# A change to a kernel

A Trainium2 kernel in raw Bass. Each change is traced through the code before it is run; then its result is given, and at the end why.

## The inputs

From the reference program:

~~~python
kernel_name = 'mk_flamingo_gated_d4_seqx_r8_118cc3'
~~~

The reference program's inputs, by name, type and shape:

~~~text
x: float32 [32, 64, 128]
ctx_768: float32 [32, 64, 96]
g_xattn: float32 [4]
g_ffn: float32 [4]
L0_xattn_W_d2v: float32 [128, 96]
L0_xattn_b_d2v: float32 [128]
L0_xattn_W_img: float32 [128, 128]
L0_xattn_b_img: float32 [128]
L0_xattn_W_txt: float32 [128, 128]
L0_xattn_b_txt: float32 [128]
L0_xattn_W_att0: float32 [64, 128]
L0_xattn_b_att0: float32 [64]
L0_xattn_W_att1: float32 [64, 128]
L0_xattn_b_att1: float32 [64]
L0_xattn_W_f1: float32 [512, 256]
L0_xattn_b_f1: float32 [512]
L0_xattn_W_f2: float32 [128, 512]
L0_xattn_b_f2: float32 [128]
L0_ffn_w_gate: float32 [384, 128]
L0_ffn_w_up: float32 [384, 128]
L0_ffn_w_down: float32 [128, 384]
L1_xattn_W_Q: float32 [128, 128]
L1_xattn_W_K: float32 [96, 128]
L1_xattn_W_V: float32 [96, 128]
L1_xattn_W_O: float32 [128, 128]
L1_xattn_ln_lat_g: float32 [128]
L1_xattn_ln_lat_b: float32 [128]
L1_xattn_ln_in_g: float32 [96]
L1_xattn_ln_in_b: float32 [96]
L1_ffn_switch_w: float32 [128, 8]
L1_ffn_switch_b: float32 [8]
L1_ffn_w1: float32 [8, 128, 512]
L1_ffn_b1: float32 [8, 512]
L1_ffn_w2: float32 [8, 512, 128]
L1_ffn_b2: float32 [8, 128]
L2_xattn_Wq: float32 [128, 128]
L2_xattn_bq: float32 [128]
L2_xattn_Wk: float32 [96, 128]
L2_xattn_bk: float32 [128]
L2_xattn_Wv: float32 [96, 128]
L2_xattn_bv: float32 [128]
L2_xattn_Wo: float32 [128, 128]
L2_xattn_bo: float32 [128]
L2_ffn_ln1_g: float32 [128]
L2_ffn_ln1_b: float32 [128]
L2_ffn_attn_w: float32 [128, 128]
L2_ffn_ln2_g: float32 [128]
L2_ffn_ln2_b: float32 [128]
L2_ffn_gate_w: float32 [8, 128]
L2_ffn_gate_proj: float32 [8, 512, 128]
L2_ffn_up_proj: float32 [8, 512, 128]
L2_ffn_down_proj: float32 [8, 128, 512]
L3_xattn_Wq: float32 [128, 1024]
L3_xattn_Wk: float32 [96, 1024]
L3_xattn_Wv: float32 [96, 1024]
L3_xattn_Wo: float32 [1024, 128]
L3_xattn_bo: float32 [128]
L3_ffn_gate_w: float32 [128, 8]
L3_ffn_gate_b: float32 [8]
L3_ffn_w1: float32 [8, 128, 512]
L3_ffn_b1: float32 [8, 512]
L3_ffn_w2: float32 [8, 512, 128]
L3_ffn_b2: float32 [8, 128]
~~~

## The kernel

This version passes the check below. Parts that the changes do not touch are left out, as marked.

~~~python
from contextlib import ExitStack
import numpy as np
import concourse.bass as bass
from concourse import mybir
F32 = mybir.dt.float32
BF16 = mybir.dt.bfloat16
I32 = mybir.dt.int32
U32 = mybir.dt.uint32
F16 = mybir.dt.float16
ALU = mybir.AluOpType
ACT = mybir.ActivationFunctionType
AX = mybir.AxisListType
RED = bass.bass_isa.ReduceOp
P = 128
B, S, D, C = 32, 64, 128, 96
T = B * S
NT = T // P
NG = B // 4
GT = 4 * S
CH = 512
NC = T // CH
E = 8
F = 512
NF = F // P
I0 = 384
NI = I0 // P
BLK = 32
EPS = 1e-5
TABLE = 14080
ARENA = TABLE + 3 * E * F
MAGIC = 1.5 * 2.0 ** 23
TOPK = {1: 1, 2: 2, 3: 2}
ST = {l: TOPK[l] * NT for l in TOPK}
TQ = {l: ST[l] + E - 1 for l in TOPK}
NQ = {l: -(-TQ[l] // 4) * 4 for l in TOPK}
SB = {l: sum(ST[m] for m in TOPK if m < l) for l in TOPK}
QB = {l: sum(TQ[m] for m in TOPK if m < l) for l in TOPK}
HMM = {1: 1, 2: 2, 3: 1}
HB = {l: sum(TQ[m] * HMM[m] for m in TOPK if m < l) for l in TOPK}
KB = {l: sum(TOPK[m] for m in TOPK if m < l) for l in TOPK}
GB = {l: NG * (l - 1) for l in TOPK}
UB = {l: 4 * GB[l] for l in TOPK}
WE = {1: 2 * F + D + NF, 2: 3 * F, 3: 2 * F + D + NF}
WS = {1: F + D + NF, 2: 2 * F, 3: F + D + NF}
NORMS = {1: 5, 2: 8, 3: 10}
NQM = max(NQ.values())
SECOND = T
XS = 8
RING = 16
AHEAD = 20
def loads_at(l, p):
    have = lambda n: min(ST[l], 1 + n + (min(n, 8) // 2))
    return range(have(p), have(p + 1))
UNITS = 4
LAYERS = 4
class Own:
    def __init__(self, eng, sem, default):
        self.eng, self.sem, self.default = eng, sem, default
        self.base, self.n, self.pending = {}, {}, []
    def __call__(self, ins, name=None, by=1):
        name = name or self.default
        ins.then_inc(self.sem(name), by)
        self.add(name, by)
        return ins
    def add(self, name, by):
        self.n[name] = self.n.get(name, 0) + by
        if name not in self.pending:
            self.pending.append(name)
    def wait(self):
        for name in self.pending:
            self.eng.wait_ge(self.sem(name), self.base.get(name, 0) + self.n[name])
        self.pending = []
    def enter(self, i, steps):
        self.outer, self.steps = dict(self.n), steps
        for name, k in steps.items():
            self.base[name] = self.n.get(name, 0) + i * k
            self.n[name] = 0
    def leave(self, turns):
        for name, k in self.steps.items():
            assert self.n[name] == k, (name, self.n[name], k)
            self.n[name] = self.outer.get(name, 0) + turns * k
        self.base, self.pending = {}, list(self.steps)
def flamingo_kernel(nc, a, out, last=2 * LAYERS):
    ctx = ExitStack()
    with ctx:
        def sb(name, shape, dt=F32):
            return ctx.enter_context(nc.sbuf_tensor(name, shape, dt))
        sems = {}
        def sem(name):
            if name not in sems:
                sems[name] = ctx.enter_context(nc.semaphore(name))
            return sems[name]
        ps = ctx.enter_context(nc.psum_tensor("ps", [P, 8, CH], F32))
# ... lines 94 to 99 left out
        before = sb("before", [P, P], BF16)
# ... lines 101 to 104 left out
        no_magic16 = sb("no_magic16", [P, 1])
        ramp_i = sb("ramp_i", [P, P], I32)
        ramp = sb("ramp", [P, P], F16)
        token_i = sb("token_i", [P, NT], I32)
        token = sb("token", [P, 2, NT], F16)
        row_mark_i = sb("row_mark_i", [P, 1], I32)
        row_mark = sb("row_mark", [P, 1])
        tile_i = sb("tile_i", [1, max(NQ.values())], I32)
        rank = sb("rank", [P, E])
        x = sb("x", [P, NT, D])
# ... lines 115 to 125 left out
        def view(lo, n, p=P):
            return arena[0:p, lo:lo + n]
# ... lines 128 to 151 left out
        WIN = {1: P, 2: P, 3: 1024}
        HEADS = {1: 8, 2: 16, 3: 16}
# ... lines 154 to 171 left out
        oh2 = sb("oh2", [P, NT, E])
        ohb = sb("ohb", [P, NT * E], BF16)
        tmpe = sb("tmpe", [P, NT, E])
        tiles_a = sb("tiles_a", [P, 2 * E])
        tiles_b = sb("tiles_b", [P, 2 * E])
        firstrow = sb("firstrow", [P, E])
        rowf = sb("rowf", [P, 2, NT])
        tile_f32 = sb("tile_f32", [P, 2, NT])
        tile_of = sb("tile_of", [P, 2, NT], F16)
        place_of = sb("place_of", [P, 2, NT], F16)
        slot_of = sb("slot_of", [P, NQM])
        second = sb("second", [P, NQM])
        source = sb("source", [P, NQM])
        row_in = sb("row_in", [P, NQM], U32)
        row_out = sb("row_out", [P, NQM], U32)
        opens = sb("opens", [P, E])
        experts_open = sb("experts_open", [P, max(TQ.values())])
        tile_before = sb("tile_before", [P, max(TQ.values())])
        bounds = sb("bounds", [P, 2, max(TQ.values())])
        in_pass = sb("in_pass", [P, max(TQ.values())])
        tile_at = sb("tile_at", [1, max(NQ.values())], I32)
        slot_at = sb("slot_at", [1, max(NQ.values())], I32)
        expert_of = sb("expert_of", [1, max(NQ.values())], I32)
        idle = sb("idle", [P, 32])
        v1 = sb("v1", [P, NT])
        v2 = sb("v2", [P, NT])
        v3 = sb("v3", [P, NT])
        rows_x = nc.dram_tensor("rows_x", (SECOND, D), F32, kind="Internal").ap()
        rows_y = nc.dram_tensor("rows_y", (SECOND + T, D), F32, kind="Internal").ap()
        loads = {}
        N_PAR = {}
        block = ctx.enter_context(nc.Block())
        def table(l):
            return view(TABLE, E * WE[l]).rearrange("p (e n) -> p e n", e=E)
        hT = view(0, 1024).rearrange("p (u f t) -> p u f t", u=2, f=NF)
        sg = view(1024, 1024).rearrange("p (u t) -> p u t", u=2)
        xq = view(6144, XS * D).rearrange("p (s d) -> p s d", s=XS)
        xqT = view(7168, RING * P).rearrange("p (u t) -> p u t", u=RING)
        wst = view(2048, 4 * 2 * F).rearrange("p (s n) -> p s n", s=4)
        yq = view(9216, max(ST.values()) * D).rearrange("p (s d) -> p s d", d=D)
        reached = view(13312, max(TQ.values()) * E).rearrange("p (q e) -> p q e", e=E)
        bounded = view(13696, max(TQ.values()) * E).rearrange("p (q e) -> p q e", e=E)
        place_hot = view(8960, 2 * NT * P // 2).bitcast(F16).rearrange("p (k j r) -> p k j r", k=2, j=NT)
        tile_hot = view(11008, 2 * NT * NQM // 2).bitcast(F16)
# ... lines 216 to 219 left out
        def _(sp):
            def load(dst, src, s):
                loads[s.name] = loads.get(s.name, 0) + 1
                sp.dma_start(dst, src, allow_slow_non_contiguous=True).then_inc(s, 16)
# ... lines 224 to 229 left out
            def col(v):
                return v.rearrange("(p o) -> p o", o=1)
# ... lines 232 to 258 left out
            load(bqk[:, 1:2], col(a["L2_xattn_bk"]), r)
            row = lambda v: v.rearrange("(o n) -> o n", o=1)
            load(bv2[:, :], col(a["L2_xattn_bv"]), r)
            load(rows[:, 0, :], row(a["L2_xattn_bo"]), r)
# ... lines 263 to 270 left out
            for l in (1, 2, 3):
# ... lines 272 to 276 left out
                else:
                    sp.wait_ge(sem("y_mm"), QB[l])
                if l == 2:
                    for i, nm in enumerate(("gate_proj", "up_proj")):
# ... lines 281 to 295 left out
                sp.dma_start(rows_x[0:T, :].rearrange("(j p) d -> p j d", p=P), xh[:, :, :]).then_inc(sem("x_stored"), 16)
                sp.wait_ge(sem("y_scattered"), 16 * (SB[l] + ST[l]))
                for n in range(4):
                    for k in range(TOPK[l]):
# ... lines 300 to 329 left out
        SHARE = 1344
        NSUB = {1: 2, 2: 4}
# ... lines 332 to 362 left out
        SCALE = {0: 128.0 ** -0.5, 1: 0.25, 2: 8.0 ** -0.5, 3: 0.125}
        CLAMP = 10000.0 / SCALE[2]
        SQRTS = {"one": 1, "two": 2, "both": 2}
        norms = []
        plan = [("one", "ctx"), ("one", "x")]
        if last >= 2: plan += [("one", "x")]
        if last >= 3: plan += [("two", "x")]
        if last >= 4: plan += [("one", "x")]
        if last >= 5: plan += [("one", "x")]
        if last >= 6: plan += [("both", "x"), ("one", "h")]
        if last >= 7: plan += [("one", "x")]
        if last >= 8: plan += [("one", "x")]
        sq_before = [sum(SQRTS[k] for k, _ in plan[:i]) for i in range(len(plan) + 1)]
        @block.gpsimd
        def _(g):
            own = Own(g, sem, "gp_own")
            own(g.memset(ident[:, :], 0.0))
            own(g.memset(ones[:, :], 1.0))
            own(g.memset(onesb[:, :], 1.0))
            own(g.memset(zero[:, :], 0.0))
            own(g.memset(magic[:, :], MAGIC))
            own(g.memset(no_magic[:, :], -MAGIC))
            own(g.memset(no_magic16[:, :], -MAGIC / 65536.0))
            own(g.memset(tiles_a[:, :], 0.0))
            own(g.memset(tiles_b[:, :], 0.0))
            own(g.iota(tile_i[:, :], pattern=[[1, max(NQ.values())]], base=0, channel_multiplier=0))
            own(g.iota(ramp_i[:, :], pattern=[[1, P]], base=0, channel_multiplier=0))
            own(g.iota(token_i[:, :], pattern=[[P, NT]], base=1, channel_multiplier=1))
            own(g.iota(row_mark_i[:, :], pattern=[[1, 1]], base=P, channel_multiplier=1))
            for i, n in ((0, COUNT0[0]), (1, COUNT0[1]), (5, COUNT0[5]), (6, COUNT0[6])):
                w = 4 if i == 1 else 1
                own(g.memset(invcount[:, i:i + w], 1.0 / n))
            for e in range(E):
                own(g.memset(rank[:, e:e + 1], float(E - e)))
            own.wait()
            own(g.affine_select(out=ident[:, :], in_=ident[:, :], compare_op=ALU.not_equal, fill=1.0, base=0,
                                pattern=[[-1, P]], channel_multiplier=1))
            own(g.affine_select(out=before[:, :], in_=onesb[:, :], compare_op=ALU.is_gt, fill=0.0, base=0,
                                pattern=[[1, P]], channel_multiplier=-1))
            own.wait()
            own(g.tensor_copy(identb[:, :], ident[:, :]), "constants")
            own(g.tensor_copy(ramp[:, :], ramp_i[:, :]))
            own(g.tensor_copy(token[:, 0, :], token_i[:, :]))
            own(g.tensor_scalar(token[:, 1, :], token_i[:, :], -1.0, None, ALU.mult))
            own(g.tensor_copy(row_mark[:, :], row_mark_i[:, :]))
            own.wait()
            g.sem_inc(sem("slot_constants"), 1)
            def sum_rows():
                g.wait_ge(sem("wsum_ready"), 1)
                g.partition_all_reduce(wtot[:, :], wsum[:, :], P, RED.add).then_inc(sem("wtot_ready"), 1)
# ... lines 413 to 417 left out
            def stage_groups(l, src):
# ... lines 419 to 426 left out
                def stage_context(i):
                    g.wait_ge(sem(f"v_mm_{l}"), i + 1)
                    cols = src[:, i * GT:i * GT + GT] if isinstance(i, int) else src[:, bass.ds(i * GT, GT)]
                    g.tensor_copy(ctxs[:, :], cols).then_inc(sem("ctx_staged"), 1)
                def cap(i, u):
                    g.wait_ge(sem("s_exp"), UNITS * i + (UB[l] + u + 1))
                    g.sem_inc(sem("gp_waited"), 1)
                    g.tensor_scalar(t["p"][:, u, :], t["p"][:, u, :], 1.0, None, ALU.min).then_inc(sem("prob"), 1)
                def group(i):
                    stage_context(i)
                    if l == 2:
                        for u in range(UNITS):
                            cap(i, u)
# ... lines 440 to 442 left out
            for l in (1, 2, 3):
# ... lines 444 to 456 left out
                if l == 2:
                    g.wait_ge(sem("var_ready"), sq_before[plan.index(("both", "x"))] + 2)
                    g.sem_inc(sem("gp_waited"), 1)
                    for j in range(NT):
                        g.tensor_scalar(hres[:, j, :], x[:, j, :], mv[:, j, 0:1], rstd[:, j:j + 1],
                                        ALU.subtract, ALU.mult).then_inc(sem("h_ready"), 1)
                def gather_tile(q):
                    if q >= XS:
                        g.wait_ge(sem("xq_T"), SB[l] + q - XS + 1)
                    g.indirect_dma_start(xq[:, q % XS, :], None, rows_x, bass.IndirectOffsetOnAxis(row_in[:, q:q + 1], 0)
                                         ).then_inc(sem(f"xq_loaded{q % XS}"), 16)
                def scatter_tile(q):
                    g.wait_ge(sem("y_taken"), QB[l] + q + E + 2)
                    g.indirect_dma_start(rows_y, bass.IndirectOffsetOnAxis(row_out[:, q:q + 1], 0), yq[:, q, :], None
                                         ).then_inc(sem("y_scattered"), 16)
                g.wait_ge(sem("x_stored"), 16 * l)
                g.wait_ge(sem("slots_ready"), l)
                gathered = 0
                for q in range(ST[l]):
                    while gathered < min(ST[l], q + AHEAD + 1):
                        gather_tile(gathered)
# ... lines 478 to 480 left out
        def _(v):
# ... lines 482 to 484 left out
            def statistics(src, tiles):
                for j in tiles:
                    own(v.bn_stats(bst[:, j, :], src[:, j, :]))
            def normalise(src, width, kind, outs, done=0):
# ... lines 489 to 493 left out
                k = sq_before[k_norm[0]]
                v.tensor_scalar(st1[:, :], mv[:, :, 1], EPS, None, ALU.add).then_inc(sem("var_ready"), 1)
                v.wait_ge(sem("sd_ready"), k + 1)
                own(v.reciprocal(rstd[:, :], st2[:, :]))
                own.wait()
                last_r = rstd
                if kind != "one":
# ... lines 501 to 503 left out
                    own.wait()
                    v.tensor_scalar(st1[:, :], rstd2[:, :], EPS, None, ALU.add).then_inc(sem("var_ready"), 1)
                    v.wait_ge(sem("sd_ready"), k + 2)
                    own(v.reciprocal(rstd2[:, :], st2[:, :]))
# ... lines 508 to 511 left out
                for j in range(NT):
                    v.tensor_scalar(outs[0][:, j, :], src[:, j, :], mv[:, j, 0:1], last_r[:, j:j + 1],
                                    ALU.subtract, ALU.mult).then_inc(sem("norm_ready"), 1)
                k_norm[0] += 1
            def scale_from(parts, floor, levels):
                own.wait()
                v.tensor_reduce(amaxp[:, :], parts, AX.X, ALU.max, apply_absolute_value=True).then_inc(sem("amaxp_ready"), 1)
                k_max[0] += 1
                v.wait_ge(sem("amaxg_ready"), k_max[0])
                if floor == 1e-8:
                    own(v.tensor_scalar(iscale[:, :], amaxg[:, :], floor, 1.0 / levels, ALU.max, ALU.mult))
                else:
                    own(v.tensor_scalar(iscale[:, :], amaxg[:, :], 1.0 / levels, floor, ALU.mult, ALU.max))
                own.wait()
                own(v.reciprocal(irecip[:, :], iscale[:, :]))
                own.wait()
            def quantise(dst, src, scratch):
                own(v.tensor_scalar(scratch, src, irecip[:, 0:1], MAGIC, ALU.mult, ALU.add))
                own.wait()
                own(v.tensor_scalar(dst, scratch, MAGIC, None, ALU.subtract))
            k_shared = [0]
            def quantise_shared(dst, src, scratch):
                v.sem_inc(sem("scale_open"), 1)
                quantise(dst[:, 0:SHARE], src[:, 0:SHARE], scratch[:, 0:SHARE])
                k_shared[0] += 1
                v.wait_ge(sem("act_quant"), k_shared[0])
            def out_scale(i, w):
                own(v.tensor_tensor(oscale[:, i:i + 1], iscale[:, :], wscale[:, w:w + 1], ALU.mult))
# ... lines 540 to 599 left out
            def chunk_maxima(buf, name, base=0, n=NC):
                for c in range(n):
                    v.wait_ge(sem(name), base + c + 1)
                    own(v.tensor_reduce(amax[:, c:c + 1], buf(c), AX.X, ALU.max, apply_absolute_value=True))
# ... lines 604 to 630 left out
            for r in range(2):
                for u in range(2):
# ... lines 633 to 638 left out
                    v.tensor_tensor(pr, sp_, smax[:, lo:lo + 8].unsqueeze(2).to_broadcast([P, 8, S]),
                                    ALU.subtract).then_inc(sem("s0_sub"), 1)
                for u in range(2):
                    lo = 8 * u
# ... lines 643 to 684 left out
            def add_tiles(name, scalar, banks=(0, 1), base=0):
                for c in range(NC):
                    v.wait_ge(sem(name), c + 1)
                    own(v.scalar_tensor_tensor(x[:, 4 * c:4 * c + 4, :],
                                               ps[:, banks[c % len(banks)], :].rearrange("p (j d) -> p j d", d=D), scalar,
                                               x[:, 4 * c:4 * c + 4, :], ALU.mult, ALU.add), name + "_used")
                    own.wait()
                    if c < NC - 1:
                        statistics(x, range(4 * c, 4 * c + 4))
                own.wait()
            add_tiles("f2_mm", oscale[:, 2:3])
            def finish():
                own.wait()
                v.sem_inc(sem("x_final"), 1)
# ... lines 699 to 704 left out
            xf = xh[:, :, :].rearrange("p j d -> p (j d)")
            def requantise_halves(buf, rounded, name=None):
                for c in range(2):
                    h = buf[:, 1024 * c:1024 * c + 1024]
# ... lines 709 to 716 left out
                    else:
                        own(ins)
            def requantise(buf, name=None, rounded=0):
                if rounded:
                    v.wait_ge(sem("rounded"), rounded)
                else:
                    own(v.tensor_scalar(buf, buf, irecip[:, 0:1], MAGIC, ALU.mult, ALU.add))
                    own.wait()
                own(v.tensor_scalar(buf, buf, MAGIC, iscale[:, 0:1], ALU.subtract, ALU.mult), name)
# ... lines 726 to 794 left out
                def divide(i):
                    v.wait_ge(sem(f"av_mm_{l}"), i + 1)
                    av = ps[:, 4, 0:2 * heads * (dh + 1)].rearrange("p (h c e) -> p h c e", c=2, e=dh + 1)
                    rec = t["rec_heads"][:, 0:2 * heads].rearrange("p (h c) -> p h c", c=2)
                    own(v.reciprocal(rec, av[:, :, :, dh]))
                    own.wait()
                    own(v.tensor_tensor(t["o"].rearrange("p (c h d) -> p h c d", c=2, d=dh), av[:, :, :, 0:dh],
                                        rec.unsqueeze(3).to_broadcast([P, heads, 2, dh]), ALU.mult), f"o_ready_{l}")
                def weigh(i, u):
                    n = 2 * sub
                    p_ = t["p"][:, u, 0:w].rearrange("p (n s) -> p n s", s=S)
                    v.wait_ge(sem("s_exp"), UNITS * i + (UB[l] + u + 1))
                    own(v.tensor_reduce(t["sum"][:, u, 0:n], p_, AX.X, ALU.add))
                    own.wait()
                    own(v.reciprocal(t["rec"][:, u, 0:n], t["sum"][:, u, 0:n]))
                    own.wait()
                    v.tensor_tensor(p_, p_, t["rec"][:, u, 0:n].unsqueeze(2).to_broadcast([P, n, S]),
                                    ALU.mult).then_inc(sem("prob"), 1)
# ... lines 813 to 825 left out
                def outputs(i, quartet):
                    v.wait_ge(sem(f"av_mm_{l}"), 2 * i + (quartet + 1))
                    o_ = t["o"].rearrange("p (k h c s) -> p k h c s", k=8, h=2, c=2)
                    for hh in range(2):
                        own(v.tensor_copy(o_[:, 4 * quartet:4 * quartet + 4, hh, 1, :],
                                          ps[:, 5, :].rearrange("p (k h s) -> p k h s", k=4, h=2)[:, :, hh, :]),
                            f"o_half_{l}")
                def add_group(i):
                    v.wait_ge(sem("att_mm"), i + (GB[l] + 1))
                    xg = x[:, 2 * i:2 * i + 2, :] if isinstance(i, int) else x[:, bass.ds(2 * i, 2), :]
                    at = ps[:, 7, 0:GT] if l == 3 else ps[:, 5, GT:2 * GT]
                    own(v.scalar_tensor_tensor(xg, at.rearrange("p (j d) -> p j d", d=D), gates[:, l:l + 1],
                                               xg, ALU.mult, ALU.add), f"x_added_{l}")
                def add_offset():
                    own.wait()
                    own(v.tensor_tensor(x[:, :, :], x[:, :, :], offset[:, :].unsqueeze(1).to_broadcast([P, NT, P]), ALU.add))
                    own.wait()
                def group_statistics(i):
                    def tile(q, h):
                        return q[:, 2 * i + h, :] if isinstance(i, int) else \
                            q[:, bass.ds(2 * i + h, 1), :].rearrange("p o d -> p (o d)")
                    own.wait()
                    for h in range(2):
                        own(v.bn_stats(tile(bst, h), tile(x, h)))
# ... lines 850 to 909 left out
            def one_hot(dst, val, vmax):
                bc = lambda q: q[:, :].unsqueeze(2).to_broadcast([P, NT, E])
                own(v.tensor_reduce(vmax[:, :], val[:, :, :], AX.X, ALU.max))
                own.wait()
                own(v.tensor_tensor(dst[:, :, :], val[:, :, :], bc(vmax), ALU.is_equal))
                own.wait()
                own(v.tensor_tensor(dst[:, :, :], dst[:, :, :], rank[:, :].unsqueeze(1).to_broadcast([P, NT, E]), ALU.mult))
                own.wait()
                own(v.tensor_reduce(v3[:, :], dst[:, :, :], AX.X, ALU.max))
                own.wait()
                own(v.tensor_tensor(dst[:, :, :], dst[:, :, :], bc(v3), ALU.is_equal))
                own.wait()
            def experts(l):
                bc = lambda q: q[:, :].unsqueeze(2).to_broadcast([P, NT, E])
                flat = lambda q: q[:, :, :].rearrange("p j e -> p (j e)")
                v.wait_ge(sem("logits"), l)
                logits = ps[:, 7, 0:NT * E].rearrange("p (j e) -> p j e", e=E)
# ... lines 927 to 932 left out
                if l == 1:
                    v.tensor_copy(ohb[:, :], flat(oh1)).then_inc(sem("choice_ready"), 1)
                    v.tensor_tensor(tmpe[:, :, :], lg[:, :, :], bc(v1), ALU.subtract).then_inc(sem("route_sub"), 1)
                    v.wait_ge(sem("route_exp"), 1)
                    own(v.tensor_reduce(v2[:, :], tmpe[:, :, :], AX.X, ALU.add))
                    own.wait()
                    own(v.reciprocal(v1[:, :], v2[:, :]))
                    own.wait()
                    own(v.tensor_scalar(v1[:, :], v1[:, :], gates[:, 4 + l:5 + l], None, ALU.mult))
                    weights = (v1,)
                else:
# ... lines 944 to 946 left out
                    v.tensor_tensor(ohb[:, :], flat(oh1), flat(oh2), ALU.add).then_inc(sem("choice_ready"), 1)
                    v.tensor_tensor(v3[:, :], v2[:, :], v1[:, :], ALU.subtract).then_inc(sem("route_sub"), 1)
                    v.wait_ge(sem("route_exp"), l)
                    own(v.tensor_scalar(v1[:, :], v3[:, :], 1.0, None, ALU.add))
                    own.wait()
                    own(v.reciprocal(v2[:, :], v1[:, :]))
                    own.wait()
                    own(v.tensor_scalar(v2[:, :], v2[:, :], gates[:, 4 + l:5 + l], None, ALU.mult))
                    own.wait()
                    own(v.tensor_tensor(v3[:, :], v3[:, :], v2[:, :], ALU.mult))
# ... lines 957 to 964 left out
                own(v.tensor_tensor(tmpe[:, :, :], ps[:, 6, 0:NT * E].rearrange("p (j e) -> p j e", e=E),
                                    first.unsqueeze(1).to_broadcast([P, NT, E]), ALU.add))
                nk, nq, np_ = TOPK[l], ST[l], TQ[l]
                own.wait()
                for k, oh in enumerate((oh1, oh2)[:nk]):
# ... lines 970 to 975 left out
                own.wait()
                own(v.tensor_scalar(tile_of[:, 0:nk, :], tile_f32[:, 0:nk, :], MAGIC, MAGIC, ALU.add, ALU.subtract))
                own.wait()
                own(v.scalar_tensor_tensor(place_of[:, 0:nk, :], tile_of[:, 0:nk, :], -float(P), rowf[:, 0:nk, :],
# ... lines 980 to 989 left out
                                    ALU.mult))
                own.wait()
                for c in range(4):
                    for k in range(nk):
                        v.tensor_tensor(place_hot[:, k, 4 * c:4 * c + 4, :],
                                        place_of[:, k, 4 * c:4 * c + 4].unsqueeze(2).to_broadcast([P, 4, P]),
                                        ramp[:, :].unsqueeze(1).to_broadcast([P, 4, P]), ALU.is_equal
                                        ).then_inc(sem("places_hot"), 1)
                own(v.tensor_scalar(opens[:, :], first, 1.0 / P, -63.5 / P, ALU.mult, ALU.add))
                own.wait()
                own(v.tensor_scalar(opens[:, :], opens[:, :], MAGIC, MAGIC, ALU.add, ALU.subtract))
                own.wait()
                own(v.scalar_tensor_tensor(opens[:, :], opens[:, :], float(ST[l] - 1), ramp[:, 0:E], ALU.min, ALU.add))
                own.wait()
                open_now = reached[:, 0:np_, :]
                own(v.tensor_tensor(open_now, ramp[:, 0:np_].unsqueeze(2).to_broadcast([P, np_, E]),
                                    opens[:, :].unsqueeze(1).to_broadcast([P, np_, E]), ALU.is_ge))
                own.wait()
                own(v.tensor_reduce(experts_open[:, 0:np_], open_now, AX.X, ALU.add))
                own.wait()
                own(v.tensor_scalar(expert_of[:, 0:np_], experts_open[0:1, 0:np_], 1.0, None, ALU.subtract))
                own.wait()
                def pass_tiles():
                    before_ = tile_before[:, 0:np_]
                    own(v.tensor_tensor(before_, ramp[:, 0:np_], experts_open[:, 0:np_], ALU.subtract))
                    own.wait()
                    own(v.tensor_scalar(tile_at[:, 0:np_], tile_before[0:1, 0:np_], 1.0, None, ALU.add))
                    own(v.tensor_scalar(in_pass[0:1, 0:np_], tile_before[0:1, 0:np_], RING - 1.5, -float(RING), ALU.is_ge, ALU.mult))
                    own.wait()
                    own(v.scalar_tensor_tensor(slot_at[:, 0:np_], in_pass[0:1, 0:np_], 1.0, tile_before[0:1, 0:np_],
                                               ALU.add, ALU.add))
                    own.wait()
                def pass_rows():
                    for k, edge in enumerate((first, tiles_b[:, E:2 * E])):
                        own(v.tensor_tensor(bounded[:, 0:np_, :], open_now,
                                            edge.unsqueeze(1).to_broadcast([P, np_, E]), ALU.mult))
                        own.wait()
                        own(v.tensor_reduce(bounds[:, k, 0:np_], bounded[:, 0:np_, :], AX.X, ALU.max))
                        own.wait()
                    for k in range(2):
                        own(v.scalar_tensor_tensor(bounds[:, k, 0:np_], tile_before[:, 0:np_], -float(P), bounds[:, k, 0:np_],
                                                   ALU.mult, ALU.add))
                    own.wait()
                    own(v.tensor_scalar(in_pass[:, 0:np_], bounds[:, 0, 0:np_], row_mark[:, 0:1], None, ALU.is_le))
                    own.wait()
                    own(v.scalar_tensor_tensor(in_pass[:, 0:np_], bounds[:, 1, 0:np_], row_mark[:, 0:1], in_pass[:, 0:np_],
                                               ALU.is_gt, ALU.mult))
                def stage(p):
                    e = v.value_load(expert_of[0:1, p:p + 1], min_val=0, max_val=E - 1)
                    if p >= 4:
                        v.wait_ge(sem("y_mm"), QB[l] + p - 3)
                        v.wait_ge(sem("y_taken"), QB[l] + p - 1)
                    v.tensor_copy(wst[:, p % 4, 0:WS[l]].unsqueeze(1), table(l)[:, bass.ds(e, 1), 0:WS[l]]
                                  ).then_inc(sem("w_staged"), 1)
                def clear(lo):
                    own(v.memset(yq[:, lo:lo + 4, :], 0.0))
                def take_output(p):
                    at = v.value_load(tile_at[0:1, p:p + 1], min_val=0, max_val=ST[l] - 1)
                    v.wait_ge(sem("y_mm"), QB[l] + p + 1)
                    v.wait_ge(sem("y_taken"), QB[l] + p + 2)
                    src = ps[:, 4 + p % 2, 0:P]
                    if l != 2:
                        own(v.tensor_tensor(sg[:, p % 2, 0:P], src, wst[:, p % 4, F:F + D], ALU.add))
                        own.wait()
                        src = sg[:, p % 2, 0:P]
                    y = yq[:, bass.ds(at, 1), :]
                    v.scalar_tensor_tensor(y, src.unsqueeze(1), in_pass[:, p:p + 1], y, ALU.mult, ALU.add
                                           ).then_inc(sem("y_taken"), 1)
                def one_pass(p):
                    if p + 2 < np_:
                        stage(p + 2)
                    if l == 2:
                        v.wait_ge(sem("h_mm"), HB[l] + 2 * p + 2)
                        v.wait_ge(sem("silu_ready"), p + 1)
                        v.tensor_tensor(hT[:, p % 2, :, :].rearrange("p f t -> p (f t)"), sg[:, p % 2, :], ps[:, 2 + p % 2, :],
                                        ALU.mult).then_inc(sem("gated_ready"), 1)
                    if p % 4 == 0 and p + 4 < ST[l]:
                        clear(p + 4)
                        own.wait()
# ... lines 1069 to 1078 left out
                own.wait()
                own(v.tensor_scalar(source[:, 0:nq], source[:, 0:nq], 1.0, None, ALU.subtract))
                own.wait()
                own(v.tensor_copy(row_in[:, 0:nq], source[:, 0:nq]))
# ... lines 1083 to 1095 left out
                own.wait()
                for p in range(np_):
                    one_pass(p)
                take_output(np_ - 1)
                if l == 1:
                    v.tensor_copy(bvs[:, :], bv2[:, 0:1].to_broadcast([P, P])).then_inc(sem("bvs_ready"), 1)
                    v.tensor_scalar(masked_bk[:, :], headmask[2][:, 0:2], bqk[:, 1:2], None, ALU.mult
                                    ).then_inc(sem("bvs_ready"), 1)
                for n in range(4):
# ... lines 1105 to 1141 left out
        def _(s):
# ... lines 1143 to 1146 left out
            def fetch_table(fn):
                s.activation(idle[:, k_idle[0]:k_idle[0] + 1], ident[:, 0:1], fn)
                k_idle[0] += 1
            def deviations(kind="one"):
                fetch_table(ACT.Sqrt)
                for _ in range(SQRTS[kind]):
                    k_norm[0] += 1
                    s.wait_ge(sem("var_ready"), k_norm[0])
                    s.activation(st2[:, :], st1[:, :], ACT.Sqrt).then_inc(sem("sd_ready"), 1)
            def to_feature(dst, w=P, g=None, b=None):
                m = m_tr[0]
                for c in range(NC):
                    s.wait_ge(sem("norm_T"), NC * m + c + 1)
                    o, i_ = dst[0:w, CH * c:CH * c + CH], ps[0:w, c % 2, :]
                    if g is None:
                        ins = s.copy(o, i_)
                    else:
                        ins = s.activation(o, i_, ACT.Identity, bias=b, scale=g)
                    ins.then_inc(sem("norm_feature"), 1)
                m_tr[0] += 1
            def fetch_weight(dst, src):
                s.dma_start(dst, src, allow_slow_non_contiguous=True).then_inc(sem("loaded_w0"), 16)
# ... lines 1169 to 1203 left out
            def linear(base, name, dst, sc, bi, banks=4):
                for c in range(NC):
                    s.wait_ge(sem("lin0"), base + c + 1)
                    s.activation(dst[:, CH * c:CH * c + CH], ps[:, 4 + c, :], ACT.Identity, bias=bias0[:, bi:bi + 1],
                                 scale=oscale[:, sc:sc + 1]).then_inc(sem(name), 1)
            k_shared = [0]
            def quantise_shared(dst, src, scratch, scale):
                own.wait()
                s.wait_ge(sem("scale_open"), scale)
                k_shared[0] += 1
                own(s.activation(scratch[:, SHARE:2048], src[:, SHARE:2048], ACT.Identity, bias=magic[:, 0:1],
                                 scale=irecip[:, 0:1]))
                own.wait()
                s.activation(dst[:, SHARE:2048], scratch[:, SHARE:2048], ACT.Identity, bias=no_magic[:, 0:1]
                             ).then_inc(sem("act_quant"), 1)
# ... lines 1219 to 1287 left out
            def attention(l):
# ... lines 1289 to 1291 left out
                def expo(i, u):
                    s.wait_ge(sem(f"s_sub_{l}"), UNITS * i + (u + 3))
                    p_ = t["p"][:, u, 0:w]
                    s.activation(p_, p_, ACT.Exp, scale=SCALE[l]).then_inc(sem("s_exp"), 1)
                def probT(i, u):
                    s.wait_ge(sem("pT_mm"), UNITS * i + (UB[l] + u + 1))
                    s.copy(t["pt"][:, u % 2, 0:sub, :], ps[:, 2 + u % 2, 0:sub * P].rearrange("p (h n) -> p h n", n=P)
                           ).then_inc(sem("pT_ready"), 1)
                def queries(i, js=range(4)):
# ... lines 1301 to 1314 left out
                    ins.then_inc(sem(f"q_ready_{l}"), 1)
                def values(i, js=range(4)):
                    if l == 3:
                        for j in js:
                            s.wait_ge(sem(f"v_mm_{l}"), 4 * i + (j + 5))
                            s.copy(t["v"][:, j // 2, 512 * (j % 2):512 * (j % 2) + 512], ps[:, 7 - j % 2, :]
                                   ).then_inc(sem(f"v_ready_{l}"), 1)
                        return
                    s.wait_ge(sem(f"v_mm_{l}"), i + 2)
                    dh = P // HEADS[l]
                    for c in range(2):
                        r = slice(64 * c, 64 * c + 64)
                        ins = s.copy(t["v"][r, :, c, 0:dh], ps[r, 7, 0:GT].rearrange("p (b d) -> p b d", d=dh))
                    ins.then_inc(sem(f"v_ready_{l}"), 1)
                def outputs(i, quartet):
                    s.wait_ge(sem(f"av_mm_{l}"), 2 * i + (quartet + 1))
                    o_ = t["o"].rearrange("p (k h c s) -> p k h c s", k=8, h=2, c=2)
                    for hh in range(2):
                        s.copy(o_[:, 4 * quartet:4 * quartet + 4, hh, 0, :],
                               ps[:, 4, :].rearrange("p (k h s) -> p k h s", k=4, h=2)[:, :, hh, :]
                               ).then_inc(sem(f"o_other_{l}"), 1)
                def output_T(i):
                    s.wait_ge(sem(f"o_T_mm_{l}"), i + 1)
                    s.copy(t["o_T"].rearrange("p (h c s) -> p c h s", h=2, c=2),
                           ps[:, 5, 0:GT].rearrange("p (c h s) -> p c h s", c=2, h=2)).then_inc(sem(f"o_T_ready_{l}"), 1)
# ... lines 1340 to 1397 left out
            def experts(l):
                fetch_table(ACT.Exp)
                def expert_weights(lo_n, hi_n):
                    t = table(2)
                    for n in range(lo_n, hi_n):
                        s.wait_ge(sem("wexp_T"), n + 1)
                        s.copy(t[:, n // 3, F * (n % 3):F * (n % 3) + F], ps[:, n % 4, :]).then_inc(sem("wexpT_ready"), 1)
# ... lines 1405 to 1414 left out
                def operand(q):
                    s.wait_ge(sem("xq_T"), SB[l] + q + 1)
                    if q >= RING:
                        s.wait_ge(sem("h_mm"), HB[l] + HMM[l] * (q - RING + E))
                    o, src = xqT[:, q % RING, :], ps[:, 6 + q % 2, 0:P]
                    if l == 2:
                        ins = s.activation(o, src, ACT.Identity, bias=lng[:, 7:8], scale=lng[:, 6:7])
                    else:
                        ins = s.copy(o, src)
                    ins.then_inc(sem("xqT_ready"), 1)
                def hidden(p):
                    if l == 2:
                        s.wait_ge(sem("h_mm"), HB[l] + 2 * p + 1)
                        s.activation(sg[:, p % 2, :], ps[:, p % 2, :], ACT.Silu).then_inc(sem("silu_ready"), 1)
                        return
                    b1 = wst[:, p % 4, F + D:F + D + NF]
                    s.wait_ge(sem("h_mm"), HB[l] + p + 1)
                    for f in range(NF):
                        s.activation(hT[:, p % 2, f, :], ps[:, p % 2, P * f:P * f + P], fn, bias=b1[:, f:f + 1]
                                     ).then_inc(sem("hidden_ready"), 1)
# ... lines 1435 to 1465 left out
        def _(t_):
# ... lines 1467 to 1469 left out
            def dense(bank, n):
                for _ in range(n):
                    pe.matmul(ps[:, bank, 0:GT], onesb[:, :], q0[:, 0:GT], start=True, stop=True)
            def tiles_T(src, w, wait, feature, each=None):
                m = m_tr[0]
                for c in range(NC):
# ... lines 1476 to 1507 left out
            def bf_tiles_T(src, w, name):
                for j in range(NT):
                    o = ps[0:w, 2 + j // 8, :].bitcast(BF16)[:, P * (j % 8):P * (j % 8) + P]
                    ins = pe.transpose(o, src[:, j, :], identb[:, :])
                    if j % 8 == 7:
                        ins.then_inc(sem(name), 1)
# ... lines 1514 to 1604 left out
            def token_products(name, n, lhsT, rhs):
                for c in range(NC):
                    if c >= 2:
                        pe.wait_ge(sem(name + "_used"), c - 1)
                    for k in range(4):
                        j = 4 * c + k
                        for f in range(n):
                            ins = pe.matmul(ps[:, c % 2, P * k:P * k + P], lhsT(f, j), rhs(f), start=(f == 0),
                                            stop=(f == n - 1))
                    ins.then_inc(sem(name), 1)
# ... lines 1615 to 1621 left out
            feature = [3 * NC]
            def norm_T(each=None):
                tiles_T(xh, D, True, feature[0], each)
                feature[0] += NC
                pe.wait_ge(sem("norm_feature"), feature[0])
                if each:
                    each(NC - 1)
# ... lines 1629 to 1649 left out
            def attention(l):
# ... lines 1651 to 1655 left out
                def apart():
                    pe.sem_inc(sem("waited"), 1)
                def at_group(src, i):
                    return src[:, i * GT:i * GT + GT] if isinstance(i, int) else src[:, bass.ds(i * GT, GT)]
# ... lines 1660 to 1733 left out
                def turn(i, u):
                    if l == 1:
                        pe.wait_ge(sem("s_exp"), UNITS * i + (u + 1))
                    elif l == 2:
                        pe.wait_ge(sem("prob"), UNITS * i + (u + 1))
                    else:
                        pe.wait_ge(sem("prob"), UNITS * i + (UB[3] - UB[2] + u + 1))
                    for k in range(sub):
                        ins = pe.transpose(ps[:, 2 + u % 2, P * k:P * k + P], t["p"][:, u, P * k:P * k + P], ident[:, :])
                    ins.then_inc(sem("pT_mm"), 1)
                def values(i, u):
                    pe.wait_ge(sem("pT_ready"), UNITS * i + (UB[l] + u + 1))
                    if l != 3:
                        if u == 0:
                            pe.wait_ge(sem(f"v_ready_{l}"), i + 1)
                            if not (isinstance(i, int) and i == 0):
                                pe.wait_ge(sem(f"o_ready_{l}"), i)
                        for k in range(sub):
                            lo = 2 * (d + 1) * (sub * u + k)
                            for hh in range(2):
                                ins = pe.matmul(ps[64 * hh:64 * hh + 64, 4, lo:lo + 2 * (d + 1)],
                                                t["pt"][:, u % 2, k, S * hh:S * hh + S],
                                                t["v"][:, HEADS[l] * hh + sub * u + k, :, :].rearrange("p c e -> p (c e)"),
                                                start=True, stop=True)
                        if u == UNITS - 1:
                            ins.then_inc(sem(f"av_mm_{l}"), 1)
                        return
# ... lines 1761 to 1778 left out
                def outputs_T(i):
                    pe.wait_ge(sem(f"o_ready_{l}"), i + 1)
                    pe.wait_ge(sem(f"x_added_{l}"), i + 1)
                    for c in range(2):
                        ins = pe.transpose(ps[:, 5, P * c:P * c + P], t["o"][:, P * c:P * c + P], ident[:, :])
                    ins.then_inc(sem(f"o_T_mm_{l}"), 1)
# ... lines 1785 to 1798 left out
                def finish_older(i):
                    older = not isinstance(i, int) or i > 1
                    if older:
                        outputs_T(i - 2)
                    values(i - 1, 0)
                    values(i - 1, 1)
                    if older:
                        project_out(i - 2)
                    dense(3, fill)
                    turn(i - 1, 2)
                    turn(i - 1, 3)
# ... lines 1810 to 1854 left out
                def entry(c):
                    if l != 3 and c == 1:
                        queries_keys(0)
# ... lines 1858 to 1868 left out
                if l != 3:
                    finish_older(NG)
                    values(NG - 1, 2)
                    values(NG - 1, 3)
                    outputs_T(NG - 1)
                    dense(3, 8)
# ... lines 1875 to 1880 left out
            def logits(l):
                def chunk(c):
                    for j in range(4 * c, 4 * c + 4):
                        ins = pe.matmul(ps[:, 7, E * j:E * j + E], xnT[:, P * j:P * j + P], gw[l][:, :],
                                        start=True, stop=True)
                    if c == NC - 1:
                        ins.then_inc(sem("logits"), 1)
                return chunk
            def attended(c):
                if c == 0:
                    pe.wait_ge(sem("prep2_ready"), 1)
                if c >= 2:
                    pe.wait_ge(sem("hres_ready"), c - 1)
                for k in range(4):
                    j = 4 * c + k
                    ins = pe.matmul(ps[:, 4 + c % 2, P * k:P * k + P], xnT[:, P * j:P * j + P], attwT[:, :],
                                    start=True, stop=True)
                ins.then_inc(sem("attw_mm"), 1)
            def experts(l):
                def expert_weights_T(lo_n, hi_n):
                    t = table(2)
                    for n in range(lo_n, hi_n):
                        if n >= 4:
                            pe.wait_ge(sem("wexpT_ready"), n - 3)
                        for f in range(NF):
                            lo = F * (n % 3) + P * f
                            ins = pe.transpose(ps[:, n % 4, P * f:P * f + P], t[:, n // 3, lo:lo + P], ident[:, :])
                        ins.then_inc(sem("wexp_T"), 1)
# ... lines 1909 to 1919 left out
                if l == 2:
                    expert_weights_T(8, 22)
                nk, nq, np_ = TOPK[l], ST[l], TQ[l]
                tok = tile_token[:, 0:nk * NT * nq].rearrange("p (k j q) -> p k j q", k=nk, j=NT)
                for c in range(4):
                    pe.wait_ge(sem("places_hot"), 4 * KB[l] + nk * (c + 1))
                    for k in range(nk):
                        for j in range(4 * c, 4 * c + 4):
                            ins = pe.matmul(ps[:, 4, 0:nq], place_hot[:, k, j, :], tok[:, k, j, :],
                                            start=(j == 0 and k == 0), stop=(j == NT - 1 and k == nk - 1))
                ins.then_inc(sem("slots_mm"), 1)
                if l == 2:
                    expert_weights_T(22, 24)
                    pe.wait_ge(sem("wexpT_ready"), 3 * E)
                else:
                    pe.wait_ge(sem("loaded_experts"), 16 * N_PAR[l])
                def load_T(q):
                    pe.wait_ge(sem(f"xq_loaded{q % XS}"), 16 * (SB[l] // XS + q // XS + 1))
                    if q >= 2:
                        pe.wait_ge(sem("xqT_ready"), SB[l] + q - 1)
                    pe.transpose(ps[:, 6 + q % 2, 0:P], xq[:, q % XS, :], ident[:, :]).then_inc(sem("xq_T"), 1)
                def hidden(p):
                    pe.wait_ge(sem("w_staged"), QB[l] + p + 1)
                    if p == 0:
                        at = 0
                    else:
                        at = pe.value_load(slot_at[0:1, p:p + 1], min_val=0, max_val=min(p, RING - 1))
                    xt = xqT[:, bass.ds(at, 1), :].rearrange("p o n -> p (o n)")
                    pe.wait_ge(sem("xqT_ready"), SB[l] + min(p, ST[l] - 1) + 1)
                    for m in range(2 if l == 2 else 1):
                        for f in range(NF):
                            lo = F * m + P * f
                            ins = pe.matmul(ps[:, 2 * m + p % 2, P * f:P * f + P], wst[:, p % 4, lo:lo + P], xt,
                                            start=True, stop=True)
                        ins.then_inc(sem("h_mm"), 1)
                def output(p):
                    e = pe.value_load(expert_of[0:1, p:p + 1], min_val=0, max_val=E - 1)
                    pe.wait_ge(sem("y_taken"), QB[l] + p + 1)
                    if l == 2:
                        pe.wait_ge(sem("gated_ready"), p + 1)
                    else:
                        pe.wait_ge(sem("hidden_ready"), NF * (p + 1) + (0 if l == 1 else NF * TQ[1]))
                    w2 = table(l)[:, bass.ds(e, 1), WS[l]:WS[l] + F].rearrange("p o n -> p (o n)")
                    for f in range(NF):
                        ins = pe.matmul(ps[:, 4 + p % 2, 0:P], hT[:, p % 2, f, :], w2[:, P * f:P * f + P],
                                        start=(f == 0), stop=(f == NF - 1))
                    ins.then_inc(sem("y_mm"), 1)
                load_T(0)
                for p in range(TQ[l]):
                    for q in loads_at(l, p):
                        load_T(q)
                    hidden(p)
                    if p:
                        output(p - 1)
                output(TQ[l] - 1)
            for l in (1, 2, 3):
                attention(l)
                if last == 2 * l + 1:
                    return
                if l == 2:
                    pe.transpose(ps[:, 7, 0:P], attw[:, :], ident[:, :])
                    pe.transpose(ps[:, 7, P:P + E], gwn[:, :], ident[0:E, 0:E]).then_inc(sem("prep2_T"), 1)
                dense(3, 14)
                if l == 2:
                    norm_T(attended)
                    dense(3, 14)
                norm_T(logits(l))
                experts(l)
                if last == 2 * l + 2:
                    return
_OUTS = [((B, S, D), "float32")]
def kernel(**inputs):
    import numpy as _np
    import concourse.bacc as _bacc
    from concourse import mybir as _mybir
    from concourse.bass_utils import run_bass_kernel_spmd as _run
    nc = _bacc.Bacc("TRN2", target_bir_lowering=False, num_devices=1)
    arrays, args = {}, {}
    for name, value in inputs.items():
        arr = _np.ascontiguousarray(value)
        arrays[f"in_{name}"] = arr
        args[name] = nc.dram_tensor(f"in_{name}", arr.shape, _mybir.dt.from_np(arr.dtype), kind="ExternalInput").ap()
    shape, dtype = _OUTS[0]
    out = nc.dram_tensor("out_0", shape, _mybir.dt.from_np(_np.dtype(dtype)), kind="ExternalOutput").ap()
# ... lines 2004 to 2007 left out
~~~

## The check

Each version is built for the chip and then run in the instruction-level simulator with its race detector on. The run must end, and the outputs must be finite and agree with the reference within bounds. A version can fail by a data race, a semaphore race, a deadlock, NaN or inf, wrong values, a read of memory that it has not written, or a refusal by the build. The simulator fills memory that was never written with NaN and refuses most reads of bytes that still belong to an earlier tile. The race detector takes semaphore waits and drains, with what follows from them, as order. Queue order serves between TensorE's matmuls and transposes, except in the row-tile case below; on another engine it does not order a compute instruction's write after an earlier compute instruction's read, whatever the distance. It also counts as data races, when nothing orders them, two engines on one PSUM bank and 32-partition quadrant, reads included; two matmuls from different row tiles of one tiling mode into one bank and quadrant; and two Pool instructions in which different Q7 cores both read or both write the same 16 partitions, the cores being counted from each operand's start partition. A wait on an engine's compute instruction covers its earlier compute instructions. Most reads of SBUF or PSUM bytes last written under another tensor's name are refused, padding included.

## Change 1, to the kernel above

~~~diff
--- before.py
+++ after.py
@@ -49,8 +49,8 @@
 RING = 16
 AHEAD = 20
 def loads_at(l, p):
-    have = lambda n: min(ST[l], 1 + n + (min(n, 8) // 2))
-    return range(have(p), have(p + 1))
+    have = lambda n: min(ST[l], n + 2 + min(max(n - 2, 0) // 2, 4))
+    return range(have(p - 1) if p else 1, have(p))
 UNITS = 4
 LAYERS = 4
 class Own:
@@ -190,7 +190,7 @@
         bounds = sb("bounds", [P, 2, max(TQ.values())])
         in_pass = sb("in_pass", [P, max(TQ.values())])
         tile_at = sb("tile_at", [1, max(NQ.values())], I32)
-        slot_at = sb("slot_at", [1, max(NQ.values())], I32)
+        pe_at = sb("pe_at", [1, max(NQ.values()) + 1, 2], I32)
         expert_of = sb("expert_of", [1, max(NQ.values())], I32)
         idle = sb("idle", [P, 32])
         v1 = sb("v1", [P, NT])
@@ -1008,6 +1008,7 @@
                 own(v.tensor_reduce(experts_open[:, 0:np_], open_now, AX.X, ALU.add))
                 own.wait()
                 own(v.tensor_scalar(expert_of[:, 0:np_], experts_open[0:1, 0:np_], 1.0, None, ALU.subtract))
+                own(v.tensor_scalar(pe_at[:, 1:np_ + 1, 0], experts_open[0:1, 0:np_], 1.0, None, ALU.subtract))
                 own.wait()
                 def pass_tiles():
                     before_ = tile_before[:, 0:np_]
@@ -1016,7 +1017,7 @@
                     own(v.tensor_scalar(tile_at[:, 0:np_], tile_before[0:1, 0:np_], 1.0, None, ALU.add))
                     own(v.tensor_scalar(in_pass[0:1, 0:np_], tile_before[0:1, 0:np_], RING - 1.5, -float(RING), ALU.is_ge, ALU.mult))
                     own.wait()
-                    own(v.scalar_tensor_tensor(slot_at[:, 0:np_], in_pass[0:1, 0:np_], 1.0, tile_before[0:1, 0:np_],
+                    own(v.scalar_tensor_tensor(pe_at[:, 0:np_ - 1, 1], in_pass[0:1, 1:np_], 1.0, tile_before[0:1, 1:np_],
                                                ALU.add, ALU.add))
                     own.wait()
                 def pass_rows():
@@ -1938,12 +1939,13 @@
                     if q >= 2:
                         pe.wait_ge(sem("xqT_ready"), SB[l] + q - 1)
                     pe.transpose(ps[:, 6 + q % 2, 0:P], xq[:, q % XS, :], ident[:, :]).then_inc(sem("xq_T"), 1)
-                def hidden(p):
+                def pass_values(p):
+                    pe.wait_ge(sem("w_staged"), QB[l] + min(p + 2, TQ[l]))
+                    _, (e, at) = nc.values_load_multi_w_load_instructions(
+                        pe_at[0:1, p, :], engines=[mybir.EngineType.PE], min_val=0, max_val=RING - 1)
+                    return (nc.s_assert_within(e, 0, E - 1) if p else None), at
+                def hidden(p, at):
                     pe.wait_ge(sem("w_staged"), QB[l] + p + 1)
-                    if p == 0:
-                        at = 0
-                    else:
-                        at = pe.value_load(slot_at[0:1, p:p + 1], min_val=0, max_val=min(p, RING - 1))
                     xt = xqT[:, bass.ds(at, 1), :].rearrange("p o n -> p (o n)")
                     pe.wait_ge(sem("xqT_ready"), SB[l] + min(p, ST[l] - 1) + 1)
                     for m in range(2 if l == 2 else 1):
@@ -1952,8 +1954,7 @@
                             ins = pe.matmul(ps[:, 2 * m + p % 2, P * f:P * f + P], wst[:, p % 4, lo:lo + P], xt,
                                             start=True, stop=True)
                         ins.then_inc(sem("h_mm"), 1)
-                def output(p):
-                    e = pe.value_load(expert_of[0:1, p:p + 1], min_val=0, max_val=E - 1)
+                def output(p, e):
                     pe.wait_ge(sem("y_taken"), QB[l] + p + 1)
                     if l == 2:
                         pe.wait_ge(sem("gated_ready"), p + 1)
@@ -1965,13 +1966,15 @@
                                         start=(f == 0), stop=(f == NF - 1))
                     ins.then_inc(sem("y_mm"), 1)
                 load_T(0)
+                at = 0
                 for p in range(TQ[l]):
                     for q in loads_at(l, p):
                         load_T(q)
-                    hidden(p)
+                    hidden(p, at)
+                    e, at = pass_values(p)
                     if p:
-                        output(p - 1)
-                output(TQ[l] - 1)
+                        output(p - 1, e)
+                output(TQ[l] - 1, pass_values(TQ[l])[0])
             for l in (1, 2, 3):
                 attention(l)
                 if last == 2 * l + 1:
~~~

### Trace

1. The diff, hunk by hunk.
- `loads_at`: new schedule of `load_T(q)` calls on TensorE; touches `xq`, banks 6 and 7, `xq_T`, `xqT_ready`, ring `xqT`.
- `slot_at` is replaced by `pe_at`, int32, shape [1, 41, 2].
- New VectorE write `pe_at[:, 1:np_ + 1, 0]`, the expert index shifted by one row.
- The slot write moves to `pe_at[:, 0:np_ - 1, 1]`, with inputs `1:np_`.
- New `pass_values(p)`: waits on `w_staged`, loads both words of `pe_at[0:1, p, :]` into TensorE registers. `hidden` takes `at`.
- `output` takes `e` and loses its own `value_load`.
- The pass loop calls `pass_values(p)` each trip and `pass_values(TQ[l])` at the end.

2. Constants. T = 2048, NT = 16. ST = {16, 32, 32}, TQ = {23, 39, 39}, NQ = {24, 40, 40}. `pe_at` has rows 0..40, 41 × 2 × 4 = 328 bytes against 160 before; the growth is small. QB = {0, 23, 62}, HB = {0, 23, 101}.

3. Load schedule. Old `have(n)` = 1 + n + min(n,8)//2; trip p ends at old `have(p+1)` = p + 2 + min(p+1,8)//2. For p = 0, 1, 2, 3, 7, 8: 2, 4, 5, 7, 13, 14. New trip p ends at p + 2 + min(max(p−2,0)//2, 4). For p = 0, 1, 2, 3, 4, 10: 2, 3, 4, 5, 7, 16. Trip 0 loads range(1, 2), and the ranges join without gaps. For l = 1 the count reaches 16 at p = 10; for l = 2 it is p + 6 from p = 10 and reaches 32 at p = 26, inside 39 trips. Every tile is loaded once. `hidden(p)` waits for `xqT_ready` ≥ SB + min(p, ST−1) + 1, which needs tile p transposed; new `have(p)` ≥ p + 2 until capped, so that tile is already issued.

4. Ring reuse: can a load depend on an `h_mm` not yet issued? `operand(q)` for q ≥ 16 waits `h_mm` ≥ HB + HMM·(q − 8), which means hidden passes 0..q−9 done. `load_T(q)` waits `xqT_ready` ≥ SB + q − 1, which is `operand(q−2)`, needing q − 10 passes. At trip p ≥ 10 the new tile is q = p + 5, needing p − 5 passes, and p are issued. The schedule is never ahead of the old one (16 against 16 at p = 10, fewer before). ScalarE's own interleave of `operand` and `hidden` (lines 1435 to 1465) is left out, and whether it calls `loads_at` is not shown.

5. New wait: `pe.wait_ge(sem("w_staged"), QB[l] + min(p + 2, TQ[l]))`. This needs `stage(p+1)`. `one_pass(p−1)` opens with `stage(p + 1)`, which for p + 1 ≥ 4 waits `y_mm` ≥ QB + p − 2 (outputs 0..p−3) and `y_taken` ≥ QB + p. At `pass_values(p)` TensorE has issued outputs 0..p−2 and hidden 0..p. At p = 5: `stage(6)` needs `y_mm` ≥ QB + 3, and four outputs are issued. The earlier `one_pass(p−2)` waits `h_mm` ≥ HB + 2(p−2) + 2, which is already issued. The `take_output` calls inside `one_pass` are left out; `take_output(p−2)` would need `y_mm` ≥ QB + p − 1, which is also issued. At p = 0 the wait needs stages 0 and 1, which come before the loop in omitted lines since `one_pass(0)` stages 2. At the end the target caps at QB + TQ, the number of stages. The printed lines form no cycle.

6. Order of the `pe_at` writes against the loads. The column-0 write is followed by `own.wait()` on VectorE before any `stage`, whose `tensor_copy` raises `w_staged`; TensorE waits on that first. The column-1 write sits in `pass_tiles`, whose call site is left out. The stronger wait of step 5 is taken before each load. Against the next layer's rewrite, TensorE's loads precede its `logits` matmuls, and VectorE waits `v.wait_ge(sem("logits"), l)` before it writes.

7. Index meaning. Row r, column 0, for r in 1..np_, holds the expert of pass r − 1. `output(p - 1, e)` uses row p, so the expert of pass p − 1. The last call uses row np_, giving pass np_ − 1. Row r, column 1, for r in 0..np_−2, holds the slot of pass r + 1, and `at` from `pass_values(p)` feeds `hidden(p + 1)`. The last use is p = np_ − 2. Every value that is used is the old value. Shapes agree: [1, np_] and [1, np_ − 1], with element step 2 on the output. The slot bound widens to 15, within the 16 slots of `xqT`.

8. Who writes every byte that the load reads? `pe_at[0:1, p, :]` covers both words of row p, whichever is used. For l = 1, np_ = 23:
- column 0 is written for rows 1..23; row 0 is not;
- column 1 is written for rows 0..21; rows 22 and 23 are not.
`pass_values(0)` reads `pe_at[0, 0, 0]`, bytes 0..3, and the line `if p else None` only drops the value after the load. `pass_values(22)` reads `pe_at[0, 22, 1]`, and `pass_values(23)` reads `pe_at[0, 23, 1]`. The tensor is new and the diff has only two writers; no memset is added on GpSimd or VectorE, and omitted unchanged lines cannot name `pe_at`. So row 0, column 0 is never written in any layer. Rows 38 and 39 of column 1 are likewise unwritten for l = 2 and 3.

9. What that read becomes. It is the first trip of layer 1's `experts`, right after `hidden(0, 0)`, on every schedule. The word holds the simulator's NaN fill, which read as int32 is outside the declared `min_val=0, max_val=RING - 1`. The value addresses nothing, so it cannot reach an output as NaN or as a wrong number. The failure is the read of unwritten memory itself, whether reported as such or through the range declared on the load. The Trainium skill does not say how a register load treats unwritten bytes or a value out of its declared range.

10. Remaining places. `nc.values_load_multi_w_load_instructions` and `nc.s_assert_within` are new calls; the operand is a two-word int32 SBUF row at a 4-byte multiple, legal by alignment. At most two `at` values and one `e` are live per trip, a small rise in register use. No semaphore wait is removed with the two `value_load` lines.

11. Weighing. The schedule and the new wait close on the printed counts (steps 3 to 5), with ScalarE's omitted interleave as a lesser, possible risk. The index shifts are right (step 7). The read of `pe_at[0, 0, 0]` is certain on every schedule and comes first, ahead of the unwritten slots at rows 22 and 23. The version would pass only if the simulator let an unused register load of unwritten bytes go unchecked. The forecast is a read of memory never written, at `pass_values(0)` in layer 1.

Verdict before the run: it reads memory that it has not written, or goes out of bounds (chance of passing: 24 in 100).

### Result

The version read memory that it had not written, or went out of bounds.

~~~text
RuntimeError: Attempt to read data for sbuf tensor pe_at (id: 109) accessed memory that's partially uninitialized
~~~

## Why change 1 failed

Another version passed the same check. Against the failing version:

~~~diff
--- before.py
+++ after.py
@@ -384,6 +384,7 @@
             own(g.memset(no_magic[:, :], -MAGIC))
             own(g.memset(no_magic16[:, :], -MAGIC / 65536.0))
             own(g.memset(tiles_a[:, :], 0.0))
+            own(g.memset(pe_at[:, :, :], 0))
             own(g.memset(tiles_b[:, :], 0.0))
             own(g.iota(tile_i[:, :], pattern=[[1, max(NQ.values())]], base=0, channel_multiplier=0))
             own(g.iota(ramp_i[:, :], pattern=[[1, P]], base=0, channel_multiplier=0))
~~~

The message names `pe_at` and says the bytes read were partially uninitialized. `pass_values(p)` loads `pe_at[0:1, p, :]`, both words of row p, while the change adds only two writers. `pe_at[:, 1:np_ + 1, 0]` covers rows 1..np_ of column 0, and `pe_at[:, 0:np_ - 1, 1]` covers rows 0..np_−2 of column 1.

In layer 1, np_ = 23. Row 0 has its slot written but not its expert word, and rows 22 and 23 have the expert but no slot. The message names no row. The read is likely `pass_values(0)`, the first in TensorE's program order, right after `hidden(0, 0)`. `if p else None` drops `e` only after the load.

The rule comes from the message, read with the code: a register load covering unwritten SBUF bytes is refused, even when the value goes unused. The old `value_load` lines read single words inside the written ranges.

The repair `own(g.memset(pe_at[:, :, :], 0))` writes all 41 × 2 words at start. The same loads then read a defined value within `min_val=0, max_val=RING - 1`. This removes the uninitialized read and leaves every consumed value unchanged.

By the code, the unwritten words feed no address or matmul, so by inference they would not reach the data on a chip. What an out-of-range word does to the declared bound was not run.

The trace in hindsight. Step 8 decided it by listing written rows against the two-word load. Recounted, one clause is false: step 4's "fewer before" fails at p = 0, where the old and new schedules both reach 2, as step 3 lists; "never ahead" still holds and the verdict does not rest on it. The message settles step 11's doubt: the simulator refuses a register load of unwritten bytes even when the value is unused. It also settles step 9's open choice, since the report is the uninitialized read and not the declared range. The further gaps, rows 22 and 23 and rows 38 and 39 of column 1, are covered by the same memset in the passing version. That version keeps the new `loads_at` and the `w_staged` wait, so the doubts of steps 4 to 6, which rested on left-out lines, close for the simulator.

To carry over. When two shifted index tables are packed into one tensor and loaded a whole row at a time, list the rows each column's writer covers. Check the first and last rows loaded, including words whose values are discarded after the load.
